# A change to a kernel

A Trainium2 kernel in raw Bass. Each change is traced through the code before it is run; then its result is given, and at the end why.

## The kernel

This version passes the check below. Parts that the changes do not touch are left out, as marked.

~~~python
from contextlib import ExitStack
import numpy as np
import concourse.bass as bass
from concourse import mybir
F32 = mybir.dt.float32
F32R = mybir.dt.float32r
BF16 = mybir.dt.bfloat16
I32 = mybir.dt.int32
ALU = mybir.AluOpType
ACT = mybir.ActivationFunctionType
AX_X = mybir.AxisListType.X
ds = bass.ds
# ... lines 13 to 16 left out
STEP = 4
# ... lines 18 to 25 left out
def gps_layer(nc, x, src, dst, edge_attr_20, edge_attr_3, edge_weight, W_in2f_s, W_in2f_v, Wf1, bf1, Wf2, bf2,
              W1_s, W1_v, W2_s, W2_v, Wq, Wk, Wv, Wo, bo, Ins_tk, gate_w, expert_w, expert_b, gamma_w, beta_w,
              rmod_w, out):
    N, D = x.shape
    E, R = edge_attr_20.shape
    C = W_in2f_s.shape[0]
    KD = D // P
    NB = 10
    NT = N // NB
# ... lines 35 to 48 left out
    STEPS = -(-RC1 // STEP)
    LOOPED = STEPS * STEP
    MSG = 8 * C
    Y0 = float(1.0 / np.sqrt(4.0 * np.pi))
    assert NB * NT == N and NT <= P and C == P and RC1 <= LOOPED <= NCOL and REM % 32 == 0 and OUT == D
# ... lines 54 to 60 left out
    with ctx:
# ... lines 62 to 67 left out
        PS = ctx.enter_context(nc.psum_tensor("PS", [P, 8, 512], F32))
        X = sb("X", [P, NB, D])
# ... lines 70 to 113 left out
        def r2(words):
            a = at[0]
            at[0] += words
            assert at[0] <= r2_words
            return R2[:, a:a + words]
        XTQ = r2(NB * KD * NT).rearrange("p (t k n) -> p t k n", t=NB, k=KD)
# ... lines 120 to 122 left out
        CHUNKS = -(-STEPS // CHUNK)
# ... lines 124 to 134 left out
        WQ = r2(KD * D).rearrange("p (k n) -> p k n", k=KD)
        MO = WQ
# ... lines 137 to 145 left out
        class Carve:
            def __init__(self, start=0):
                self.at = start
            def __call__(self, words):
                a = self.at
                self.at += words
                assert self.at <= r1_words, self.at
# ... lines 153 to 179 left out
        assert c1.at <= acc_at
# ... lines 181 to 190 left out
        assert X8 - 1 + ZW <= ZPAD
# ... lines 192 to 194 left out
        rows2 = c1(2 * D).rearrange("p (s n) -> p s n", s=2)
        gam_row, be_row = rows2[0:X8, 0, :], rows2[0:X8, 1, :]
        gamT = c1(KD * X8).rearrange("p (k e) -> p k e", k=KD)
        rmod = c1(KD * X8).rearrange("p (k e) -> p k e", k=KD)
        BSL = 2
        bslot = [R1[:, vn_at + n * KD * D:vn_at + (n + 1) * KD * D].rearrange("p (k n) -> p k n", k=KD)
                 for n in range(BSL)]
        assert BSL * KD <= NB
        bsum_at = [sorted_at, sorted_at + D, sorted_at + 2 * D, listed_at, listed_at + D, mi_at, mi_at + D, mi_at + 2 * D]
        assert sorted_at + 3 * D <= sorted_at + 5 * RC1 and listed_at + 2 * D <= listed_at + 2 * RC1 + 2 * SPARE * (NB + 1)
        bsum = [R1[:, w:w + D] for w in bsum_at]
        acc = R1[:, acc_at:r1_words]
        wf2_high = rounded("wf2_high", 0, [P, 4, C])
        wf2_low = rounded("wf2_low", D, [P, 4, C])
        c2 = Carve(2 * D)
        ST = c2(COLS * REC).rearrange("p (s r) -> p s r", r=REC)
        idxst = c2(COLS).bitcast(I32)
        hidden_at = c2.at
        h_high = rounded("h_high", c2.at, [P, 2, 512])
        h_low = rounded("h_low", c2.at + 1024, [P, 2, 512])
        c2(2048)
        wf1_parts = rounded("wf1_parts", c2.at, [P, P])
        c2(P)
        assert c1_early <= c2.at - P <= acc_at
        in_hidden = 4 * 512 // RC1
        mask_at = [hidden_at + b * RC1 if b < in_hidden else kn_at + (b - in_hidden) * RC1 for b in range(NB)]
        assert c1_early <= hidden_at and (NB - in_hidden) * RC1 <= 3 * D
        block_mask = [R1[:, w:w + RC1] for w in mask_at]
        RBS, GBS, MBS, OHS, PSS = 6, 5, 2, 3, 4
        GROWS, MROWS = 5, 7
        c3 = [r2_words + acc_at]
        def below(words):
            c3[0] -= words
            assert c3[0] >= 0
            return RR[:, c3[0]:c3[0] + words]
        GB = below(GBS * TPQ * GROWS * C).rearrange("p (s t k n) -> p s t k n", s=GBS, t=TPQ, k=GROWS)
        RB = below(RBS * TPQ * REC).rearrange("p (s t r) -> p s t r", s=RBS, t=TPQ)
        OH = below(OHS * TPQ * P).rearrange("p (s t n) -> p s t n", s=OHS, t=TPQ)
        MB = below(MBS * TPQ * MROWS * C).rearrange("p (s t k n) -> p s t k n", s=MBS, t=TPQ, k=MROWS)
        def record_slot(q):
            return RB[:, (q + 4) % RBS, 0:tiles_in(q)]
        def message_slot(q):
# ... lines 237 to 242 stand in the diff
            return max(MIX.index(u) for u in tiles_over) + 1
        class Late(Carve):
            def __call__(self, words):
                a = self.at
                self.at += words
                assert self.at <= r2_words + acc_at, self.at
                return RR[:, a:a + words]
        XGS, YBS = 4, 4
        c4 = Late()
        AT = c4(2 * 8 * P).rearrange("p (s k n) -> p s k n", s=2, k=8)
        comb_t = AT.rearrange("p s k n -> p (s k n)")[:, 0:NB * NT].rearrange("p (t n) -> p t n", t=NB)
        XS_at = c4.at
        S1 = c4(2 * 4 * P).rearrange("p (s k n) -> p s k n", s=2, k=4)
        sz = c4(2 * P).rearrange("p (s n) -> p s n", s=2)
        xT = c4(2 * KD * NT).rearrange("p (s k n) -> p s k n", s=2, k=KD)
        xs_high = rounded("slot_rows_high", XS_at, [P, 2, KD, P], r2_base)
        xs_low = rounded("slot_rows_low", XS_at + 2 * KD * P, [P, 2, KD, P], r2_base)
        assert XS_at + 4 * KD * P <= c4.at
        XF_at = c4.at
        XF = c4(NB * D).rearrange("p (t n) -> p t n", t=NB)
        XG = RR[:, XF_at:XF_at + XGS * D].rearrange("p (s n) -> p s n", s=XGS)
        YB = RR[:, XF_at + XGS * D:XF_at + (XGS + YBS) * D].rearrange("p (s n) -> p s n", s=YBS)
        assert XGS + YBS <= NB
        def per_tile(n):
            return c4(NB * n).rearrange("p (t e) -> p t e", t=NB)
        lg, prob, comb, rank, sel, place = [per_tile(X8) for _ in range(6)]
        pick = c4(2 * NB * X8).rearrange("p (k t e) -> p k t e", k=2, t=NB)
        picked = c4(2 * NB * X8).rearrange("p (k t e) -> p k t e", k=2, t=NB)
        cum = c4((NB + 1) * X8).rearrange("p (t e) -> p t e", e=X8)
        cmp_at = c4.at
        cmp_a = c4(3 * X8 * X8).rearrange("p (t a b) -> p t a b", a=X8, b=X8)
        cmp_b = c4(3 * X8 * X8).rearrange("p (t a b) -> p t a b", a=X8, b=X8)
        st1 = c4(16)[:, 0:NB]
        cgk = c4(2 * NB).rearrange("p (k t) -> p k t", k=2)
        rowf = c4(2 * NB).rearrange("p (k t) -> p k t", k=2)
        xrow = c4(2 * NB).bitcast(I32).rearrange("p (k t) -> p k t", k=2)
        yrow = c4(2 * NB).bitcast(I32).rearrange("p (k t) -> p k t", k=2)
        region0 = c4(X8)
        etot, eslot, eend, efirst, elast = [c4(X8) for _ in range(5)]
        own0, jump = c4(X8), c4(X8)
        MORE = SLOTS - X8
        slot_no, slot_pos, slot_e, slot_a, slot_b = [c4(MORE) for _ in range(5)]
        slot_cmp = c4(MORE * X8).rearrange("p (s e) -> p s e", e=X8)
        slot_x = RR[:, cmp_at:cmp_at + MORE * X8].rearrange("p (s e) -> p s e", e=X8)
        assert MORE * X8 <= 6 * X8 * X8
# ... lines 288 to 291 left out
        assert c4.at <= WH_at and WL_at + 3 * KD * OUT == r2_words + acc_at and KD * OUT == 2 * MSG
# ... lines 293 to 309 left out
        def landed(c):
            return 16 * STEP * len(range(c, STEPS, RING))
# ... lines 312 to 345 left out
        y_psum, mix_added = sem("mix_psum"), sem("mix_added")
# ... lines 347 to 364 left out
        acc_zero = sem("sums_zeroed")
# ... lines 366 to 380 left out
        logit_psum, logit_read = sem("logit_psum"), sem("logit_read")
        sel_ready, place_psum, rows_ready = sem("choice_ready"), sem("place_psum"), sem("rows_ready")
        tables = sem("row_tables_filled")
        dispatched = sem("tokens_dispatched")
        total_psum, slots_ready, yrows_ready = sem("expert_totals_psum"), sem("slots_ready"), sem("output_rows_ready")
        shift_ready, prob_exp = sem("logits_shifted"), sem("logits_exp")
        comb_ready, combT_psum, combT_ready = sem("combine_ready"), sem("combineT_psum"), sem("combineT_ready")
        bias_psum, bias_added = sem("expert_bias_psum"), sem("expert_bias_added")
        def slot_in(n):
            k = n % XGS
            if n < X8:
                return rec_in[k], 16 * (len(range(k, GROUPS, RBS)) + n // XGS + 1)
            return gathered[k], all_gathers(k) + 16 * len(range(X8 + k, n + 1, XGS))
        xg_psum, xs_ready = sem("slot_rowsT_psum"), sem("slot_rowsT_ready")
        xl_ready = sem("slot_rowsT_low_ready")
        eo_psum, yb_ready = sem("expert_psum"), sem("expert_rows_ready")
        y_out = [(beta_in[k], 16 * len([e for e in range(X8) if beta_slot(e) == k])) for k in range(BSL)]
        y_out += [(x_in[k], 32) for k in range(YBS - BSL)]
        YGS = RING + 1
        yg_in = [(scattered[k], landed(k)) for k in range(RING)]
        yg_in.append((gathered[XGS], all_gathers(XGS)))
        assert X8 % XGS == 0
        final = sem("token_rows_added")
        o_out = sem("output_stored")
        block = ctx.enter_context(nc.Block())
        row_parts = (slice(0, NT // 16 * 16), slice(NT // 16 * 16, NT))
        quads = [(t, min(4, NB - t)) for t in range(0, NB, 4)]
        batches = [(0, 3), (3, 3), (6, 2), (8, 2)]
        PLACED = [t0 + n - 1 + 3 for t0, n in batches]
        place_bank = [4 * (t % 2) + 1 for t in PLACED]
        total_bank = 7
        NODE_STEPS = PLACED[-1] + 1
        def logit_bank(t):
            return 4 * (t % 2)
        COUNT_TILE = 7
        TILE_STEP, PER = 3, 6
        CTX_STEP = TILE_STEP + PER * NB - 1
        WO_STEP = CTX_STEP + 2
        BETA_PER = 2
        early = 4
        beta_step = [CTX_STEP - PER * (early - n) for n in range(early)]
        beta_step += list(range(CTX_STEP, CTX_STEP + X8 * KD // BETA_PER - early))
# ... lines 423 to 428 stand in the diff
        ZERO_PARTS = NB
        assert BB_STEP < STEPS and WO_STEP + KD < BB_STEP
        SHIFT_SLOT, COMB_SLOT = X8, X8 + 4
        def w_bank(m, j):
            return 3 + (m * STEP + j) % 3
        def exists(i, c):
            return not isinstance(i, int) or RING * i + c < STEPS
        def columns_of(i, c):
            first = (i * RING + c) * STEP
            return slice(first, first + STEP) if isinstance(i, int) else ds(first, STEP)
        @block.sync
        def _(sp):
            xv = x.rearrange("(t p) d -> p t d", p=NT)
            def load_x(ts, s):
                for rows in row_parts:
                    sp.dma_start(X[rows, ts, :], xv[rows, ts, :]).then_inc(s, 16)
            def load_projection(dest, wt, s):
                sp.dma_start(dest[:, 0, :], wt[0:C, :]).then_inc(s, 16)
                sp.dma_start(dest[:, 1:KD, :], wt[C:D, :].rearrange("(c i) n -> c i n", i=3)).then_inc(s, 16)
            def load_features(k):
                first = k * CHUNK * STEP
                n = min(CHUNK * STEP, FULL - first)
                rows = edge_attr_20[0:P * FULL, :].rearrange("(p c) r -> p c r", p=P)
                sp.dma_start(Fe[:, k % 2, 0:n, :], rows[:, first:first + n, :]).then_inc(f_in[k % 2], 16)
                if k == CHUNKS - 1:
                    sp.dma_start(Fe[0:REM, k % 2, n, :], edge_attr_20[P * FULL:E, :]).then_inc(f_in[k % 2], 16)
            def blank_region(e):
                rows = xs_dram[e * REGION:(e + 1) * REGION, :].rearrange("(p c) d -> p c d", p=P)
                sp.dma_start(rows, blank.unsqueeze(1).to_broadcast([P, NB, D])).then_inc(regions_blank, 16)
            def load_beta(e):
                last = [b for b in range(e) if beta_slot(b) == beta_slot(e)]
                if last:
                    sp.wait_ge(beta_used, last[-1] + 1)
                else:
                    sp.wait_ge(ctx_psum, KD * (beta_slot(e) + 1))
                sp.dma_start(bslot[beta_slot(e)], beta_w[e].rearrange("(k p) n -> p k n", p=P))\
                    .then_inc(beta_in[beta_slot(e)], 16)
            load_x(slice(0, 2), x_in[0])
            sp.dma_start(wsv[:, 0, :], W_in2f_s).then_inc(wsv_in, 16)
            sp.dma_start(wsv[:, 1, :], W_in2f_v).then_inc(wsv_in, 16)
            load_projection(WV, Wv, wqkv_in[2])
            load_x(slice(2, NB), x_in[1])
# ... lines 471 to 491 left out
            for k in range(2, CHUNKS):
# ... lines 493 to 497 left out
                elif k == CHUNKS - 3:
                    load_beta(1)
                elif k == CHUNKS - 2:
# ... lines 501 to 513 left out
            for q in range(GROUPS):
# ... lines 515 to 520 left out
                if q == LATE_RECORDS:
                    sp.wait_ge(y_psum, NB)
# ... lines 523 to 547 left out
            for t in range(NB):
                sp.wait_ge(final, 2 * (t + 1))
                for rows in row_parts:
                    sp.dma_start(out[t * NT:(t + 1) * NT, :][rows, :], X[rows, t, :]).then_inc(o_out, 16)
# ... lines 552 to 555 left out
        def _(pool):
# ... lines 557 to 663 left out
            for m in range(STEPS):
                scatter(m // RING, m % RING)
                if m in spare_step:
                    spare_record(LOOPED + SPARE_FIRST + spare_step.index(m))
# ... lines 668 to 732 left out
        def _(act):
# ... lines 734 to 737 left out
            def moments_of(ts):
                for t in ts:
                    if t > 2:
                        act.wait_ge(moments, t - 2)
                    a.activation(b2_rows[0:NT, :], X[0:NT, t, :], ACT.Copy, scale=-1.0 / D,
                                 accum_out=mean[0:NT, t:t + 1]).then_inc(moments, 1)
                for t in ts:
# ... lines 745 to 747 left out
                    a.activation(bb[0:NT, :], X[0:NT, t, :], ACT.Square, bias=mean[0:NT, t:t + 1],
# ... lines 749 to 753 left out
            def evac_xT(t):
                act.wait_ge(xT_psum, t + 1)
                a.activation(XTQ[:, t, :, :].rearrange("p k n -> p (k n)"), PS[:, t % 2, 0:KD * NT], ACT.Copy)\
# ... lines 757 to 782 left out
            def copy_qT(t):
                act.wait_ge(qT_psum, t + 1)
                a.activation(XTQ[:, t, :, :].rearrange("p k n -> p (k n)"), PS[:, 6, 0:KD * NT], ACT.Copy)\
# ... lines 786 to 856 left out
            def filters(i, c):
                m = i * RING + c
                t, r = divmod(m - TILE_STEP, PER)
# ... lines 860 to 885 left out
            for m in range(STEPS):
                filters(m // RING, m % RING)
            def direction_products(q):
                act.wait_ge(g_ready, q + 1)
                for t in range(tiles_in(q)):
                    if q >= MBS:
                        act.wait_ge(summed, tiles(q - MBS) + t + 1)
                    else:
                        act.wait_ge(y_psum, mixed_before(q, t))
# ... lines 895 to 974 left out
        def _(dve):
# ... lines 976 to 981 left out
            def statistics(ts, part):
                dve.wait_ge(x_in[part], 32)
                for t in ts:
                    last = v.bn_stats(stats[0:NT, t, :], X[0:NT, t, :])
# ... lines 986 to 996 left out
            def normal(t):
                if t >= XNS:
                    dve.wait_ge(xT_psum, t - XNS + 1)
                v.tensor_scalar(XN[0:NT, t % XNS, :], X[0:NT, t, :], mean[0:NT, t:t + 1], rstd[0:NT, t:t + 1],
# ... lines 1001 to 1145 left out
            def low(i, c):
                m = i * RING + c
                h = c % 2
                dve.wait_ge(hh_ready, m + 1)
                if real((m - 1) * STEP):
                    dve.wait_ge(w_psum, (m - 1) * STEP)
                v.tensor_tensor(h_low[:, h, :], hT[:, h, :], h_high[:, h, :].bitcast(F32), ALU.subtract)\
                    .then_inc(hl_ready, 1)
            def column(i, c, j):
                m = i * RING + c
                dve.wait_ge(w_psum, m * STEP + j + 1)
                v.tensor_tensor(ST[:, c * STEP + j, 0:4 * C], PS[:, w_bank(m, j), :], b2_rows, ALU.add)\
                    .then_inc(w_dve, 1)
            def context_bias(k):
                dve.wait_ge(mo_psum, k + 1)
                if k == 0:
                    dve.wait_ge(bo_in, 16)
                v.scalar_tensor_tensor(MO[:, k, :], bo_b, 1.0 / HEADS, PS[:, 6, :], ALU.mult, ALU.add).then_inc(mo_ready, 1)
            def add_context(t):
                dve.wait_ge(ctx_psum, t + 1)
                for hh in range(2):
                    r, h = slice(hh * DH, (hh + 1) * DH), slice(hh * DH, (hh + 1) * DH)
                    last = v.tensor_tensor(ctxT[r, :, h], ctxT[r, :, h],
                                           PS[r, 7, :].rearrange("p (k n) -> p k n", k=KD)[:, :, h], ALU.add)
                last.then_inc(ctx_ready, 1)
            def mixing_weights():
                dve.wait_ge(w12_in, 16 * 5)
                v.tensor_scalar(w1s[:, :, :], w1s[:, :, :], float(1 / np.sqrt(2 * C)), None, ALU.mult)
                v.tensor_scalar(w1v[:, :, :], w1v[:, :, :], float(1 / np.sqrt(2 * C)), None, ALU.mult)
                v.tensor_scalar(w2s[:, :], w2s[:, :], float(1 / np.sqrt(C)), None, ALU.mult)
                v.tensor_scalar(w2v[:, :], w2v[:, :], float(1 / np.sqrt(C)), None, ALU.mult)
            def router_parts():
                dve.wait_ge(mi_psum, 1)
                step(v.tensor_scalar(mi, PS[:, 7, 0:KD], 1.0 / NI, None, ALU.mult))
                step(v.memset(one_row, 0.0))
                v.memset(one_row[:, X8 - 1:X8], 1.0)
                v.tensor_copy(mi_bc, mi.unsqueeze(2).to_broadcast([P, KD, P])).then_inc(z_ready, 1)
                v.tensor_copy(gamT, PS[:, 7, X8:(KD + 1) * X8].rearrange("p (k e) -> p k e", k=KD))\
                    .then_inc(gamT_ready, 1)
            def router_rows():
                dve.wait_ge(gam_psum, 1)
                v.tensor_copy(gam8, PS[:, 7, 0:X8])
                v.tensor_copy(rgam, PS[:, 7, 8:8 + X8])
# ... lines 1189 to 1195 stand in the diff
                slot = bslot[beta_slot(e)]
                for k in range(BETA_PER * p % KD, BETA_PER * p % KD + BETA_PER):
                    if k == 0:
                        dve.wait_ge(beta_in[beta_slot(e)], 16 * (beta_round(e) + 1))
                        last = v.tensor_scalar(bsum[e], slot[:, k, :], mi[:, k:k + 1], None, ALU.mult)
                    else:
                        last = v.scalar_tensor_tensor(bsum[e], slot[:, k, :], mi[:, k:k + 1], bsum[e], ALU.mult, ALU.add)
                    if k < KD - 1:
                        step(last)
                if k == KD - 1:
                    last.then_inc(beta_used, 1)
            def expert_rows():
                dve.wait_ge(beta_psum, X8)
                v.scalar_tensor_tensor(bb[0:X8, :], be_row, gcol[0:X8, :], PS[0:X8, 7, :], ALU.mult, ALU.add)\
                    .then_inc(router_ready, 1)
                dve.wait_ge(router_ready, 1)
            def group_offsets():
                step(v.tensor_copy(tA[:, 0:GROUPS], goff[:, :]))
                step(v.tensor_scalar(tB[:, 0:QUADS], tA[:, 0:QUADS], endg[:, 0:1], None, ALU.is_ge))
                for b in range(1, NB - 1):
                    step(v.scalar_tensor_tensor(tB[:, 0:QUADS], tA[:, 0:QUADS], endg[:, b:b + 1], tB[:, 0:QUADS],
                                                ALU.is_ge, ALU.add))
                step(v.tensor_scalar(tA[:, QUADS:GROUPS], tA[:, QUADS:GROUPS], -float(QUADS), None, ALU.add))
                step(v.tensor_scalar(tB[:, QUADS:GROUPS], tA[:, QUADS:GROUPS], endp[:, 0:1], None, ALU.is_ge))
                for b in range(1, NB - 1):
                    step(v.scalar_tensor_tensor(tB[:, QUADS:GROUPS], tA[:, QUADS:GROUPS], endp[:, b:b + 1],
                                                tB[:, QUADS:GROUPS], ALU.is_ge, ALU.add))
                step(v.tensor_scalar(goff[:, :], tB[:, 0:GROUPS], float(MSG), None, ALU.mult))
            def zero_sums(n):
                words = NB * MSG // ZERO_PARTS
                v.memset(acc[:, n * words:(n + 1) * words], 0.0).then_inc(acc_zero, 1)
            def filters(m):
                i, c = divmod(m, RING)
                t, r = divmod(m - TILE_STEP, PER)
                if m == 1:
                    router_parts()
                elif m == 2:
                    router_rows()
                elif m == GOFF_STEP:
                    group_offsets()
                elif m == BB_STEP:
                    expert_rows()
                stage(i, c)
                if exists(i, c + 2):
                    hidden(i, c + 2)
                if exists(i, c + 1):
                    low(i, c + 1)
                column(i, c, 1)
                if 1 <= t <= NB and r == 0:
                    add_context(t - 1)
                if 0 <= t < NB and r == 4:
                    normalise(KN[0:NT, t % 2, :], smk, k_exp, t, k_norm)
                if m + 5 == (CHUNKS - 2) * CHUNK - 1:
                    blank_features()
                if exists(i, c + 5):
                    stage_f_low(i, c + 5)
                column(i, c, 2)
                if 0 <= t < NB and r == 1:
                    shift(6, QW[0:NT, :], mxq, q_psum, t, q_shift)
                elif 0 <= t < NB and r == 2:
                    normalise(QW[0:NT, :], smq, q_exp, t, q_norm)
                elif 0 <= t < NB and r == 3:
                    shift(7, KN[0:NT, t % 2, :], mxk, k_psum, t, k_shift)
                if m in beta_step:
# ... lines 1260 to 1265 stand in the diff
            pair_places()
            hidden(0, 1)
            stage_f_low(0, 3)
            dve.wait_ge(b2_ready, 1)
            low(0, 0)
            stage_f_low(0, 4)
            dve.wait_ge(dirs_ready, 1)
            dve.wait_ge(v_psum, NB)
            for s in range(2):
                dve.wait_ge(tab_out[s], 32 * (NB // 2))
            for m in range(STEPS):
                filters(m)
            def scalar_parts(q):
                n = tiles_in(q)
                dve.wait_ge(rec_in[q % RBS], 16 * (q // RBS + 1))
                dve.wait_ge(gathered[q % GBS], gathers(q))
                gb = GB[:, q % GBS, 0:n]
                v.tensor_tensor(gb[:, :, 0:2, :].rearrange("p t k n -> p k t n"),
                                record_slot(q)[:, :, 0:2 * C].rearrange("p t (k n) -> p k t n", k=2),
                                gb[:, :, 1, :].unsqueeze(1).to_broadcast([P, 2, n, C]), ALU.mult).then_inc(g_ready, 1)
            def onehot_of(q, t):
                if t >= tiles_in(q):
                    return
                if q >= OHS and t == 0:
                    dve.wait_ge(summed, tiles(q - OHS + 1))
                rec = record_slot(q)[:, t, 4 * C:REC]
                v.tensor_scalar(OH[:, q % OHS, t, 0:NT], iota_f[:, 0:NT], rec[:, 3:4], rec[:, 5:6], ALU.is_equal,
                                ALU.mult).then_inc(onehot, 1)
            def dot_first(q):
                p = message_slot(q)
                dve.wait_ge(pc_ready, tiles(q + 1))
                v.tensor_tensor(p[:, :, 4, :], p[:, :, 4, :], p[:, :, 5, :], ALU.add).then_inc(dot_sum, 1)
            def dot_second(q):
                p = message_slot(q)
                dve.wait_ge(dot_sum, 2 * q + 1)
                v.tensor_tensor(p[:, :, 4, :], p[:, :, 4, :], p[:, :, 6, :], ALU.add).then_inc(dot_sum, 1)
            def message_d(q):
                n = tiles_in(q)
                vec = GB[:, q % GBS, 0:n, 2:5, :]
                v.tensor_tensor(vec, vec, record_slot(q)[:, :, 2 * C:3 * C].unsqueeze(2).to_broadcast([P, n, 3, C]),
                                ALU.mult).then_inc(d_ready, 1)
            def message_b(q):
                m = message_slot(q)
                dve.wait_ge(dot_sum, 2 * q + 2)
                if q >= MBS:
                    dve.wait_ge(summed, tiles(q - MBS + 1))
                v.tensor_tensor(m[:, :, 3, :], m[:, :, 4, :], record_slot(q)[:, :, 3 * C:4 * C], ALU.mult)\
                    .then_inc(b_ready, 1)
            def flush(q):
                word = dve.value_load(goff[0:1, q:q + 1], min_val=0, max_val=(NB - 1) * MSG)
                dve.wait_ge(summed, tiles(q + 1))
                if q:
                    dve.wait_ge(flushed, q)
                dst_ap = acc[0:NT, ds(word, MSG)]
                b = 2 * (q % PSS)
                v.tensor_tensor(dst_ap, dst_ap, PS[0:NT, b:b + 2, :].rearrange("p b n -> p (b n)"), ALU.add)\
# ... lines 1322 to 1339 stand in the diff
                        onehot_of(0, t)
                elif n == 7:
                    scalar_parts(1)
                    onehot_of(1, 0)
                elif n == 8:
                    dot_first(0)
                    dot_second(0)
                    message_d(0)
# ... lines 1348 to 1353 stand in the diff
                    scalar_parts(q)
                    onehot_of(q, 0)
                if old:
                    dot_first(q - 1)
                if q >= 3:
                    flush(q - 3)
                if old:
                    dot_second(q - 1)
                if new:
                    onehot_of(q, 1)
                if old:
                    message_d(q - 1)
                if new:
                    onehot_of(q, 2)
                if old:
                    message_b(q - 1)
                if new:
                    onehot_of(q, 3)
            def activate(t):
                dve.wait_ge(s_ln, t + 1)
                dve.wait_ge(v1_ready, t + 1)
                v.scalar_tensor_tensor(S1[:, t % 2, 0, 0:NT], PS[:, 4 * (t % 2) + 2, 0:NT], 0.0, sz[:, t % 2, 0:NT],
                                       ALU.max, ALU.add).then_inc(s_ready, 1)
            def add_gnn(t):
                gnn = PS[0:NT, 3, :]
                dve.wait_ge(g_psum, t + 1)
                v.tensor_tensor(X[0:NT, t, 0:C], X[0:NT, t, 0:C], gnn[:, 0:C], ALU.add)
                xi = X[0:NT, t, C:D].rearrange("p (c i) -> p c i", i=3)
                v.tensor_tensor(xi, xi, gnn[:, C:D].rearrange("p (i c) -> p c i", i=3), ALU.add).then_inc(x1_ready, 1)
                dve.wait_ge(x1_ready, t + 1)
                step(v.bn_stats(stats[0:NT, t, :], X[0:NT, t, :]))
                step(v.bn_aggr(aggr[0:NT, t, :], stats[0:NT, t, :]))
                v.tensor_scalar(var_eps[0:NT, t:t + 1], aggr[0:NT, t, 1:2], EPS, None, ALU.add).then_inc(var2_ready, 1)
            def normal2(t):
                dve.wait_ge(rstd2_ready, t + 1)
                v.tensor_scalar(XF[0:NT, t, :], X[0:NT, t, :], aggr[0:NT, t, 0:1], rstd[0:NT, t:t + 1], ALU.subtract,
                                ALU.mult).then_inc(xf_ready, 1)
            def read_logits(t):
                dve.wait_ge(logit_psum, t + 1)
                c = KD * NT
                v.tensor_tensor(lg[0:NT, t, :], PS[0:NT, logit_bank(t), c:c + X8], rgam[0:NT, :], ALU.add)\
                    .then_inc(logit_read, 1)
            def choose(b):
# ... lines 1397 to 1498 left out
            def add_bias(t):
                dve.wait_ge(bias_psum, t + 1)
                v.tensor_tensor(X[0:NT, t, :], X[0:NT, t, :], PS[0:NT, 4 + t % 4, :], ALU.add).then_inc(bias_added, 1)
            def add_rows(t):
                dve.wait_ge(yg_in[t % YGS][0], yg_in[t % YGS][1] + 32 * (t // YGS + 1))
                dve.wait_ge(bias_added, t + 1)
                for k in range(2):
                    if k:
                        dve.wait_ge(final, 2 * t + 1)
                    v.scalar_tensor_tensor(X[0:NT, t, :], YG[0:NT, t, k, :], cgk[0:NT, k, t:t + 1], X[0:NT, t, :],
# ... lines 1509 to 1528 left out
            for n in range(SLOTS):
# ... lines 1530 to 1532 left out
                elif n == SHIFT_SLOT - 1:
                    shifted_logits()
                elif n == SHIFT_SLOT:
                    output_rows()
                elif n == SHIFT_SLOT + 2:
# ... lines 1538 to 1545 left out
        def _(pe):
            te = nc.tensor
            idn = ident[0:NT, 0:NT]
            pe.wait_ge(consts, 1)
            def transpose_x(t):
# ... lines 1551 to 1553 left out
                for k in range(KD):
                    src_ap = XN[0:NT, t % XNS, 0:C] if k == 0 else XN[0:NT, t % XNS, C + k - 1:D:3]
                    last = te.transpose(PS[:, t % 2, k * NT:(k + 1) * NT], src_ap, idn)
# ... lines 1557 to 1559 left out
            for t in range(NB):
# ... lines 1561 to 1567 left out
                for k in range(KD):
                    last = te.matmul(PS[0:NT, 2, k * C:(k + 1) * C], XTQ[:, t, k, :], wsv[:, min(k, 1), :],
# ... lines 1570 to 1575 left out
                elif t >= 2:
                    pe.wait_ge(v_ready, t - 1)
                for k in range(KD):
                    last = te.matmul(PS[0:NT, 3 + t % 2, :], XTQ[:, t, k, :], WV[:, k, :], start=(k == 0),
                                     stop=(k == KD - 1))
                last.then_inc(v_psum, 1)
                if t == COUNT_TILE:
                    pe.wait_ge(counts_ready, NB)
                    te.matmul(PS[:, 7, 0:NB], ltri[:, :], cnt, start=True, stop=True)
                    te.matmul(PS[:, 7, NB:2 * NB], ones[:, 0:P], cnt, start=True, stop=True).then_inc(counts_psum, 1)
# ... lines 1586 to 1589 left out
            def query(t, k):
                if k == 0 and t == 0:
                    pe.wait_ge(wqkv_in[0], 32)
                elif k == 0:
                    pe.wait_ge(qT_ready, t)
                last = te.matmul(PS[0:NT, 6, :], XTQ[:, t, k, :], WQ[:, k, :], start=(k == 0), stop=(k == KD - 1))
                if k == KD - 1:
                    last.then_inc(q_psum, 1)
            def key(t, k):
                if k == 0 and t == 0:
                    pe.wait_ge(wqkv_in[1], 32)
                    pe.wait_ge(gam_read, 1)
                elif k == 0:
                    pe.wait_ge(ctx_ready, t)
                last = te.matmul(PS[0:NT, 7, :], XTQ[:, t, k, :], WK[:, k, :], start=(k == 0), stop=(k == KD - 1))
                if k == KD - 1:
                    last.then_inc(k_psum, 1)
            def query_transposes(t):
                pe.wait_ge(q_norm, t + 1)
                for k in range(KD):
                    last = te.transpose(PS[:, 6, k * NT:(k + 1) * NT], QW[0:NT, k * P:(k + 1) * P], idn)
                last.then_inc(qT_psum, 1)
            def context(t):
                pe.wait_ge(k_norm, t + 1)
                for k in range(KD):
                    last = te.matmul(PS[:, 7, k * P:(k + 1) * P], VN[0:NT, t, k * P:(k + 1) * P],
                                     KN[0:NT, t % 2, k * P:(k + 1) * P], start=True, stop=True)
                last.then_inc(ctx_psum, 1)
            def context_wo(k):
                if k == 0:
                    pe.wait_ge(wo_in, 16)
                    pe.wait_ge(ctx_ready, NB)
                    pe.wait_ge(qT_ready, NB)
                else:
                    pe.wait_ge(mo_ready, k)
                te.matmul(PS[:, 6, :], ctxT[:, k, :], wo[:, k, :], start=True, stop=True).then_inc(mo_psum, 1)
            def router_inputs():
                pe.wait_ge(ffn_small_in, 64)
                for k in range(KD):
                    te.matmul(PS[:, 7, k:k + 1], ins_sb[:, k * P:(k + 1) * P], ones[0:NI, 0:1], start=True, stop=True)
                for k in range(KD):
                    last = te.transpose(PS[:, 7, (k + 1) * X8:(k + 2) * X8], gam_row[:, k * P:(k + 1) * P],
                                        ident[0:X8, 0:X8])
                last.then_inc(mi_psum, 1)
            def router_gamma():
                pe.wait_ge(z_ready, 1)
                pe.wait_ge(gamT_ready, 1)
                for lo, w in ((0, gamT), (8, rmod)):
                    for k in range(KD):
                        te.matmul(PS[:, 7, lo:lo + X8], mi_bc[:, k, :], w[:, k, :], start=(k == 0), stop=(k == KD - 1))
                for k in range(KD):
# ... lines 1641 to 1656 stand in the diff
                pe.wait_ge(beta_used, e + 1)
                te.matmul(PS[0:ZW, 7, :], one_row[:, X8 - 1 - e:X8 - 1 - e + ZW], bsum[e], start=(e == 0),
                          stop=(e == X8 - 1)).then_inc(beta_psum, 1)
            def transposes(i, c):
                m = i * RING + c
                pe.wait_ge(f_staged, m + 1)
                if real(m):
                    pe.wait_ge(fT_ready, m)
                for j in range(STEP):
                    last = te.matmul(PS[:, 0, j * P:(j + 1) * P], Fst[:, c % 2, j, :], ident_r[:, :], start=True, stop=True)
                last.then_inc(f_used, 1)
            def layer1(i, c):
                m = i * RING + c
                pe.wait_ge(fT_ready, m + 1)
                if real(m - 1):
                    pe.wait_ge(h_ready, m - 1)
                te.matmul(PS[:, 1 + c % 2, :], wf1_parts[:, :], fT[:, c % 2, :], start=True, stop=True)\
                    .then_inc(z_psum, 1)
            pe.wait_ge(w_rounded, 5)
            te.matmul(PS[:, 3, :], ones2[:, :], b2hl[:, :], start=True, stop=True).then_inc(b2_psum, 1)
            transposes(0, 0)
            transposes(0, 1)
            pe.wait_ge(wf2_l, 1)
            layer1(0, 0)
            layer1(0, 1)
            transposes(0, 2)
            transposes(0, 3)
            layer1(0, 2)
            pe.wait_ge(b2_ready, 1)
            pe.wait_ge(wf2_l, 2)
            def layer2(i, c, j):
                m = i * RING + c
                if j == 0:
                    pe.wait_ge(hl_ready, m + 1)
                column = m * STEP + j - 3
                if column >= 0 and column % STEP == 0:
                    pe.wait_ge(w_act, column // STEP + 1)
                elif column >= 0:
                    pe.wait_ge(w_dve, column // STEP * (STEP - 1) + column % STEP)
                edges = slice(j * P, (j + 1) * P)
                if j == 0:
                    te.matmul(PS[:, w_bank(m, 0), :], ones2[:, :], b2hl[:, :], start=True, stop=False)
                for part, weights in ((h_high, wf2_high), (h_high, wf2_low), (h_low, wf2_high)):
                    last = te.matmul(PS[:, w_bank(m, j), :], part[:, c % 2, edges],
                                     weights[:, :, :].rearrange("p k n -> p (k n)"),
                                     start=(j > 0 and weights is wf2_high and part is h_high), stop=part is h_low)
                last.then_inc(w_psum, 1)
            def beside(m, j):
                t, r = divmod(m - TILE_STEP, PER)
                if m == 0 and j == 3:
                    router_inputs()
                elif m == 1 and j == 3:
                    router_gamma()
                elif 0 <= t < NB and r == 0 and j in (1, 2):
                    query(t, j - 1)
                elif 0 <= t < NB and r == 1 and j in (0, 2):
                    query(t, 2 + j // 2)
                elif 0 <= t < NB and r == 2 and j in (1, 3):
                    key(t, j // 2)
                elif 0 <= t < NB and r == 3 and j in (0, 2):
                    key(t, 2 + j // 2)
                elif 0 <= t < NB and r == 4 and j == 2:
                    query_transposes(t)
                elif 0 <= t < NB and r == PER - 1 and j == 2:
                    context(t)
                elif WO_STEP <= m < WO_STEP + KD and j == 0:
# ... lines 1723 to 1728 stand in the diff
                beside(m, 0)
                if exists(i, c + 3):
                    layer1(i, c + 3)
                layer2(i, c, 1)
                beside(m, 1)
                if exists(i, c + 4):
                    transposes(i, c + 4)
                layer2(i, c, 2)
                beside(m, 2)
                layer2(i, c, 3)
# ... lines 1739 to 1746 stand in the diff
            pe.wait_ge(w_dve, STEPS * (STEP - 1))
            def sums(q):
                b = 2 * (q % PSS)
                n = tiles_in(q)
                pe.wait_ge(onehot, tiles(q + 1))
                pe.wait_ge(d_ready, q + 1)
                if q >= PSS:
                    pe.wait_ge(flushed, q - PSS + 1)
                elif q == PSS - 1:
                    pe.wait_ge(mix_added, NB)
                for t in range(n):
                    te.matmul(PS[0:NT, b, :], OH[:, q % OHS, t, 0:NT],
                              GB[:, q % GBS, t, 1:5, :].rearrange("p k n -> p (k n)"),
                              start=(t == 0), stop=(t == n - 1))
                pe.wait_ge(b_ready, q + 1)
                for t in range(n):
                    te.matmul(PS[0:NT, b + 1, :], OH[:, q % OHS, t, 0:NT],
                              message_slot(q)[:, t, 0:4, :].rearrange("p k n -> p (k n)"),
                              start=(t == 0), stop=(t == n - 1)).then_inc(summed, 1)
            for q in range(GROUPS):
                sums(q)
            def transpose_sums(t):
                if t >= 2:
                    pe.wait_ge(aT_ready, t - 1)
                if t >= 6:
                    pe.wait_ge(logit_read, t - 5)
                if t - 4 in PLACED:
                    pe.wait_ge(rows_ready, PLACED.index(t - 4) + 1)
                for k in range(8):
                    last = te.transpose(PS[:, 4 * (t % 2) + k // 4, (k % 4) * NT:(k % 4 + 1) * NT],
                                        acc[0:NT, t * MSG + k * C:t * MSG + (k + 1) * C], idn)
                last.then_inc(aT_psum, 1)
            def first_mixing(t):
                h, bank = t % 2, 4 * (t % 2) + 2
                pe.wait_ge(aT_ready, t + 1)
                if t >= 2:
                    pe.wait_ge(s_ready, t - 1)
                    pe.wait_ge(v1_ready, t - 1)
                for k in range(2):
                    te.matmul(PS[:, bank, 0:NT], w1s[:, k, :], AT[:, h, 7 * k, 0:NT], start=(k == 0), stop=(k == 1))
                for k in range(2):
                    last = te.matmul(PS[:, bank, NT:4 * NT].rearrange("p (k n) -> p k n", n=NT), w1v[:, k, :],
                                     AT[:, h, 4 - 3 * k:7 - 3 * k, 0:NT], start=(k == 0), stop=(k == 1))
                last.then_inc(sv_psum, 1)
            def second_mixing(t):
# ... lines 1792 to 1796 left out
                for k in range(4):
                    last = te.matmul(PS[0:NT, 3, k * C:(k + 1) * C], S1[:, h, k, 0:NT],
                                     w2v[:, :] if k else w2s[:, :], start=True, stop=True)
                last.then_inc(g_psum, 1)
            def transpose_xf(t):
# ... lines 1802 to 1804 left out
                for k in range(KD):
                    last = te.transpose(PS[:, 7, k * NT:(k + 1) * NT], XF[0:NT, t, k * P:(k + 1) * P], idn)
                last.then_inc(xfT_psum, 1)
            def router_logits(t):
# ... lines 1809 to 1813 left out
                for k in range(KD):
                    last = te.matmul(PS[0:NT, logit_bank(t), c:c + X8], xT[:, t % 2, k, :], gate[:, k, :],
                                     start=(k == 0), stop=(k == KD - 1))
                last.then_inc(logit_psum, 1)
            def earlier_choices(b):
# ... lines 1819 to 1824 left out
                te.matmul(PS[0:NT, place_bank[b], 0:n * X8], ltri[0:NT, 0:NT], chosen, start=True, stop=False)
                te.matmul(PS[0:NT, place_bank[b], 0:n * X8], ones[0:NT, 0:NT], passed, start=False, stop=True)\
                    .then_inc(place_psum, 1)
                if b == len(batches) - 1:
                    pe.wait_ge(xT_copied, NB)
                    te.matmul(PS[:, total_bank, 0:X8], ones[0:NT, 0:P], cum[0:NT, NB, :], start=True, stop=True)\
# ... lines 1831 to 1849 left out
            def slot_transposes(n):
# ... lines 1851 to 1853 left out
                for k in range(KD):
                    last = te.transpose(PS[:, n % 2, k * P:(k + 1) * P], XG[:, n % XGS, k * P:(k + 1) * P], ident[:, :])
                last.then_inc(xg_psum, 1)
            def slot_product(n):
# ... lines 1858 to 1868 left out
                for j, (x, w, k) in enumerate(terms):
                    if j == 0:
                        pe.wait_ge(xs_ready, n + 1)
                    elif j == 2 * KD:
                        pe.wait_ge(xl_ready, n + 1)
                    last = te.matmul(PS[:, 2 + n % 2, :], x[:, n % 2, k, :], w[:, k, :], start=(j == 0),
# ... lines 1875 to 1877 left out
            for n in range(SLOTS):
# ... lines 1879 to 1881 left out
                if n == COMB_SLOT:
                    pe.wait_ge(comb_ready, 1)
                    for u in range(NB):
                        last = te.transpose(PS[0:X8, 4 + u // 4, (u % 4) * NT:(u % 4 + 1) * NT], comb[0:NT, u, :], idn)
# ... lines 1886 to 1888 left out
            for t in range(NB):
                if t >= 4:
                    pe.wait_ge(bias_added, t - 3)
                te.matmul(PS[0:NT, 4 + t % 4, :], comb_t[0:X8, t, :], bb[0:X8, :], start=True, stop=True)\
# ... lines 1893 to 1910 left out
~~~

## The check

Each version is built for the chip and then run in the instruction-level simulator with its race detector on. The run must end, and the outputs must be finite and agree with the reference within bounds. A version can fail by a data race, a semaphore race, a deadlock, NaN or inf, wrong values, a read of memory that it has not written, or a refusal by the build. The simulator fills memory that was never written with NaN and refuses most reads of bytes that still belong to an earlier tile.

## Change 1, to the kernel above

~~~diff
--- before.py
+++ after.py
@@ -237,6 +237,9 @@
             return MB[:, (q + 1) % MBS, 0:tiles_in(q)]
         MIX = [(t + 7) % NB for t in range(NB)]
         LATE_RECORDS = 4
+        DEALT = 4
+        def mix_bank(n):
+            return 6 if n < DEALT else 6 + n % 2
         def mixed_before(q, t):
             freed = (t + 1) * MROWS * C - 1 if (q + 1) % MBS == 0 else NB * KD * NT - 1
             tiles_over = [u for u in range(NB) if u * KD * NT <= freed and (u + 1) * KD * NT > (q + 1) % MBS * TPQ * MROWS * C]
@@ -423,6 +426,9 @@
         unit_step = [max(beta_step[(e + 1) * KD // BETA_PER - 1] + 2, CTX_STEP + 2 + e) for e in range(X8)]
         BB_STEP = unit_step[-1] + 1
         GOFF_STEP = WO_STEP + 1
+        MIX_STEP = WO_STEP + KD + 2
+        assert MIX_STEP + 2 * DEALT < STEPS
+        mix_turn = [(2 * n + d, j) for n in range(DEALT) for d, j in ((0, 3), (1, 0), (1, 1), (1, 3))]
         SPARE_FIRST = 9
         spare_step = [10 * (n + 1) for n in range(NCOL - LOOPED - SPARE_FIRST)]
         assert spare_step[-1] < STEPS
@@ -1189,7 +1195,7 @@
                 v.tensor_copy(gcol[0:X8, :], PS[0:X8, 7, 16:17]).then_inc(gam_read, 1)
             def add_mix(n):
                 dve.wait_ge(y_psum, n + 1)
-                v.tensor_tensor(X[0:NT, MIX[n], :], X[0:NT, MIX[n], :], PS[0:NT, 6 + n % 2, :], ALU.add)\
+                v.tensor_tensor(X[0:NT, MIX[n], :], X[0:NT, MIX[n], :], PS[0:NT, mix_bank(n), :], ALU.add)\
                     .then_inc(mix_added, 1)
             def beta_parts(p):
                 e = BETA_PER * p // KD
@@ -1260,6 +1266,8 @@
                     beta_parts(beta_step.index(m))
                 if WO_STEP <= m < WO_STEP + KD:
                     context_bias(m - WO_STEP)
+                if m >= MIX_STEP + 2 and (m - MIX_STEP) % 2 == 0 and m <= MIX_STEP + 2 * DEALT:
+                    add_mix((m - MIX_STEP) // 2 - 1)
                 column(i, c, 3)
             stage_f_low(0, 2)
             hidden(0, 0)
@@ -1322,18 +1330,17 @@
                     .then_inc(flushed, 1)
             mixing_weights()
             zero_sums(0)
-            for n in range(NB):
-                if n < 4:
-                    zero_sums(2 * n + 1)
-                    zero_sums(2 * n + 2)
-                elif n == 4:
+            for n in range(DEALT, NB):
+                if n < DEALT + 4:
+                    zero_sums(2 * (n - DEALT) + 1)
+                    zero_sums(2 * (n - DEALT) + 2)
+                elif n == DEALT + 4:
                     zero_sums(ZERO_PARTS - 1)
                 add_mix(n)
-                if n == 4:
+                if n == DEALT:
                     for c in range(RING):
                         dve.wait_ge(scattered[c], landed(c))
                     dve.wait_ge(empty_scattered, 16 * (NCOL - LOOPED))
-                    dve.wait_ge(acc_zero, ZERO_PARTS)
                 elif n == 6:
                     scalar_parts(0)
                     for t in range(TPQ):
@@ -1348,6 +1355,7 @@
                     message_b(0)
             for t in range(1, TPQ):
                 onehot_of(1, t)
+            dve.wait_ge(acc_zero, ZERO_PARTS)
             for q in range(2, GROUPS + 3):
                 new, old = q < GROUPS, q <= GROUPS
                 if new:
@@ -1641,16 +1649,20 @@
                     last = te.matmul(PS[0:X8, 7, 16:17], gamT[:, k, :], mi[:, k:k + 1], start=(k == 0),
                                      stop=(k == KD - 1))
                 last.then_inc(gam_psum, 1)
-            def mix(n):
-                if n == 0:
+            def mix(n, ks):
+                if n == 0 and ks[0] == 0:
                     pe.wait_ge(mo_ready, KD)
+                if n == DEALT + 1 - DEALT % 2:
                     pe.wait_ge(router_ready, 1)
-                if n >= 2:
+                if 0 < n <= DEALT and ks[0] == 0:
+                    pe.wait_ge(mix_added, n)
+                elif n > DEALT + 1:
                     pe.wait_ge(mix_added, n - 1)
-                for k in range(KD):
-                    last = te.matmul(PS[0:NT, 6 + n % 2, :], XTQ[:, MIX[n], k, :], MO[:, k, :], start=(k == 0),
+                for k in ks:
+                    last = te.matmul(PS[0:NT, mix_bank(n), :], XTQ[:, MIX[n], k, :], MO[:, k, :], start=(k == 0),
                                      stop=(k == KD - 1))
-                last.then_inc(y_psum, 1)
+                if ks[-1] == KD - 1:
+                    last.then_inc(y_psum, 1)
             def beta(e):
                 if e == 0:
                     pe.wait_ge(ctx_ready, NB)
@@ -1723,6 +1735,9 @@
                     context_wo(m - WO_STEP)
                 elif m in unit_step and j == 2:
                     beta(unit_step.index(m))
+                elif MIX_STEP <= m < MIX_STEP + 2 * DEALT and (m - MIX_STEP, j) in mix_turn:
+                    n, k = divmod(mix_turn.index((m - MIX_STEP, j)), KD)
+                    mix(n, (k,))
             def filters(m):
                 i, c = divmod(m, RING)
                 layer2(i, c, 0)
@@ -1739,8 +1754,8 @@
                 beside(m, 3)
             for m in range(STEPS):
                 filters(m)
-            for n in range(NB):
-                mix(n)
+            for n in range(DEALT, NB):
+                mix(n, range(KD))
             pe.wait_ge(h_ready, STEPS)
             pe.wait_ge(fT_ready, STEPS)
             pe.wait_ge(w_act, STEPS)
~~~

### Trace

1. The diff, hunk by hunk.
- `DEALT = 4` and `mix_bank(n)`: bank 6 for n < 4, otherwise 6 + n % 2.
- `MIX_STEP`, an assertion on `STEPS`, and the table `mix_turn` of (step offset, j).
- `add_mix` reads `mix_bank(n)`.
- Vector `filters(m)` gains `add_mix` before `column(i, c, 3)`.
- The Vector tail loop runs n = 4..9, `zero_sums` is re-indexed, and the `acc_zero` wait moves behind the loop.
- `mix(n, ks)`: partial products, with changed waits on `mo_ready`, `router_ready` and `mix_added`.
- `beside` gains a mix branch, and the PE tail runs n = 4..9.

2. Constants. KD = 4 follows from KD*OUT == 2*MSG, MSG = 8*C and C = 128. X8 is taken as 8, which fits the columns 0, 8 and 16 of bank 7. CTX_STEP = 3 + 60 - 1 = 62 and WO_STEP = 64. `beta_step` = 38, 44, 50, 56, 62..73. `unit_step` is then 64, 65, 66, 67, 69, 71, 73, 75, and BB_STEP = 76. MIX_STEP = 64 + 4 + 2 = 70. The new assertion needs 78 < STEPS, while the old one needs 76 < STEPS. The size of E is not printed, so a refusal at STEPS = 77 or 78 cannot be excluded from the lines. `DEALT` looks fitted to the bound, and no printed line contradicts it.

3. Are all products dealt exactly once? `mix_turn` holds (2n,3), (2n+1,0), (2n+1,1), (2n+1,3), which is 16 entries. `divmod(index, KD)` gives n = 0..3 and k = 0..3. For n = 0: step 70 j 3, then step 71 j 0, 1, 3. For n = 3: step 76 j 3, then step 77 j 0, 1, 3. Do earlier branches shadow any of them? At m = 70, t = (70-3)//6 = 11, so the query, key and context branches are off. The `context_wo` branch ends at m = 67. `beta` uses j == 2, which no mix entry uses. All 16 are issued.

4. Vector side: m = 72, 74, 76, 78 gives (m-70)//2 - 1 = 0, 1, 2, 3. With STEPS > 78 the last one runs. The tail takes 4..9. The increments of `y_psum` and `mix_added` both total 10, and each semaphore shows increments from one engine in the printed lines, in n order. `then_inc(y_psum, 1)` sits under `ks[-1] == KD - 1`, so once per n for both (k,) and range(4).

5. Does splitting the accumulation over steps damage bank 6? The Trainium skill's PSUM page says a first matmul clears the written bits of its own bank over the quadrants written. Between k = 0 and k = 3 the PE issues `layer2` into banks 3..5, `transposes` into 0, `layer1` into 1 and 2, and `beta` into 7. None touches bank 6. Only k = 0 has start set. The open group in bank 7 (`beta`, e = 0..7) is likewise untouched, because mixes 0..3 stay in bank 6.

6. Bank 6 reuse, trip by trip.
- n = 0 waits `mo_ready` 4. Those increments are attached to the `context_bias` operations, which read bank 6 and write `MO`, so both the old bank contents and the new `MO` are covered.
- n = 1, 2, 3 wait `mix_added` 1, 2, 3 at k = 0, after the previous read of bank 6.
- n = 4 (`ks[0] == 0`, n <= DEALT) waits `mix_added` 4, then writes bank 6.
- n = 5 writes bank 7. The condition `n == DEALT + 1 - DEALT % 2` gives 5, so it waits `router_ready` 1, attached to the `expert_rows` read of bank 7.
- n = 6 waits `mix_added` 5, which is the read of n = 4 in bank 6. n = 7 waits 6, the read of n = 5 in bank 7. n = 9 waits 8, the read of n = 7.
Every Vector read waits `y_psum` n + 1 first. No collision in bank 6 or 7. `sums(3)`, using banks 6 and 7, still waits `mix_added` NB.

7. Can the new waits close a cycle? At m = 72 the PE issues `layer2(72, 3)`, then waits `mix_added` 1. The Vector reaches `add_mix(0)` in step 72 after `hidden` 74, `low` 73, `column` 1, `stage_f_low` 77, `column` 2 and `beta_parts(14)`. `low(73)` waits `w_psum` 288, which is everything through step 71. `column` 2 needs `layer2(72, 2)`, already issued. `layer1(74)` was issued in PE step 71, and `transposes(75)` in step 71. `beta_parts` waits on a load released by `beta_used`, a Vector increment. `add_mix(0)` needs `y_psum` 1, from step 71 j 3. Without the change, `layer2(73, 1)` already needed `w_dve` 72*3 + 2, the same `column` 2, and `layer2(73, 0)` already needed `low(73)`. The new wait is only slightly earlier, behind nothing the PE still owes. The bodies of `stage` and `stage_f_low` and the ScalarE filters are left out.
Last trip: `add_mix(3)` at 78 needs `y_psum` 4, from step 77. PE `mix(4)` after the loop needs `mix_added` 4. The `expert_rows` at 76 needs `beta_psum` 8, from step 75 j 2. This closes.

8. Operands of the early mixes. `MIX` = 7, 8, 9, 0 for n = 0..3. `XTQ` tiles are last written by `copy_qT`. `context_wo(0)` waits `qT_ready` NB on the PE before step 70, so the reads are ordered. `X[0:NT, MIX[n], :]` is read in the printed lines by the statistics, moments and `normal`, all feeding the projections finished before `v_psum` NB, which the Vector waits before its filters. Writing X at step 72 overlaps no printed reader.

9. Does anyone use `y_psum` as evidence that all filter steps are over? Previously `y_psum` >= 1 implied that; now 1..4 do not. `direction_products` waits `mixed_before(q, t)`, which can be as low as 3 or so, and writes message slots over R2. Before that it waits `g_ready` q + 1. `g_ready` 1 comes from `scalar_parts(0)` at n == 6, after `add_mix(6)` waited `y_psum` 7, and `mix(6)` is issued after the PE loop. MATMULs complete in program order per the Trainium skill's TensorE page, so all filters are done. The sync queue waits `y_psum` NB, unchanged. Other waits, if any, stand in left-out lines.

10. Zeroing: part 0 before the loop; n = 4..7 gives 1,2 / 3,4 / 5,6 / 7,8; n = 8 gives 9. Ten parts, ten increments. Part 3 used to follow `y_psum` 1 and now follows `y_psum` 5, so it is no less ordered against the PE. Is `acc` read before the moved wait? The branches at n = 6..8 touch GB, RB, OH and message slots, all carved below `acc_at`. The first `flush(0)` is at q = 3, after `dve.wait_ge(acc_zero, ZERO_PARTS)`. Could that wait starve? All ten memsets precede it on the same queue.

11. The waits on `scattered` and `empty_scattered` moved from old n == 4 to n == DEALT, the same n, still ahead of `scalar_parts(0)`.

12. Weighing. No fault is found. The riskiest new access is the PE writing bank 6 at step 72 j 3 after the Vector read of n = 0; `if 0 < n <= DEALT and ks[0] == 0: pe.wait_ge(mix_added, n)` closes it. What remains is the unseen value of STEPS and left-out waits on `acc_zero` or `y_psum`. The forecast is a pass.

Verdict before the run: it passes the check (chance of passing: 88 in 100).

### Result

The version passed the check. It also gave the right result on a Trainium2 chip.

## Why change 1 passed

A near version deadlocked:

~~~text
DeadlockException: Deadlock detected!
simulate(): machine quiescent with 12 timeline(s) still parked — deadlock:
  Core 0: DVE waits for PE, PE waits for DVE.
  Core 0: DVE is stuck at I-9832 (TensorTensor, kernel.py:1162): filter_psum (Sem184) is 290 and must be >= 291. PE I-15882 (Matmult, kernel.py:1711) would add 1, but comes 8 instructions after I-15872, where PE is stuck; 25 more instructions would add to it.
  Core 0: PE is stuck at I-15872 (Matmult, kernel.py:1661): mix_added (Sem162) is 0 and must be >= 1. DVE I-9841 (TensorTensor, kernel.py:1197) would add 1, but comes 5 instructions after I-9832, where DVE is stuck; 9 more instructions would add to it.
[cut]
~~~

From that version to this one:

~~~diff
--- before.py
+++ after.py
@@ -429,4 +429,5 @@
         MIX_STEP = WO_STEP + KD + 2
         assert MIX_STEP + 2 * DEALT < STEPS
+        mix_turn = [(2 * n + d, j) for n in range(DEALT) for d, j in ((0, 3), (1, 0), (1, 1), (1, 3))]
         SPARE_FIRST = 9
         spare_step = [10 * (n + 1) for n in range(NCOL - LOOPED - SPARE_FIRST)]
@@ -1266,7 +1267,7 @@
                 if WO_STEP <= m < WO_STEP + KD:
                     context_bias(m - WO_STEP)
-                column(i, c, 3)
                 if m >= MIX_STEP + 2 and (m - MIX_STEP) % 2 == 0 and m <= MIX_STEP + 2 * DEALT:
                     add_mix((m - MIX_STEP) // 2 - 1)
+                column(i, c, 3)
             stage_f_low(0, 2)
             hidden(0, 0)
@@ -1735,7 +1736,7 @@
                 elif m in unit_step and j == 2:
                     beta(unit_step.index(m))
-                elif MIX_STEP <= m < MIX_STEP + 2 * DEALT and j in (1, 3):
-                    n, second = divmod(m - MIX_STEP, 2)
-                    mix(n, (2 * second + j // 2,))
+                elif MIX_STEP <= m < MIX_STEP + 2 * DEALT and (m - MIX_STEP, j) in mix_turn:
+                    n, k = divmod(mix_turn.index((m - MIX_STEP, j)), KD)
+                    mix(n, (k,))
             def filters(m):
                 i, c = divmod(m, RING)
~~~

The easiest place to break is PE step 72, where `mix(1, (0,))` waits `mix_added` 1. That increment comes only from `add_mix(0)`, which stands in Vector step 72 behind `column(i, c, 2)`. Each engine runs its own list in order, so the PE must issue everything that column needs before it waits.

The near version dealt products at `j in (1, 3)`, so `mix(1, (0,))` stood at m = 72, j = 1, before `layer2(i, c, 2)`. Its run shows the result. `filter_psum`, evidently `w_psum`, is 290 = 72*4 + 2. DVE needs 291, which is the `layer2(i, c, 2)` product, and its TensorTensor is `column(72, 2)`. PE I-15872 waits for `mix_added` 1 ahead of I-15882, which would supply 291.

`mix_turn` puts k = 0 at offset (2n, 3), after `layer2(i, c, 3)`. `w_psum` can then reach 292, column 2 can run, `add_mix(0)` follows it, and column 3 comes after that. Turns 2 and 3 repeat this at steps 74 and 76.

The earlier place of `add_mix` alone would not cure the cycle, because it still follows column 2; this is from the code, not run. The rule comes from the code and the message: an in-order engine must not wait on a value whose producer sits behind its own later work. Bank 6 reuse rests on the same `mix_added` waits.

The trace in hindsight. The forecast was right. Step 7 decided it: at step 72 the PE has issued `layer2(72, 2)` and `layer2(72, 3)` before waiting for `mix_added` 1, and `low(73)` asks only for 288. Step 6 closed the reuse of bank 6. The doubt of step 2 about STEPS is settled: the build passed, so 78 < STEPS. The near message agrees, since 290 + 1 + 25 = 316 = 79*4. Step 7 left the bodies of `stage`, `stage_f_low` and the ScalarE filters open, and step 9 left other `y_psum` waits open; the simulator pass shows none of them failed there. The value 8 for X8 in step 2 was inferred, not printed.

To carry over. When work that waits on another engine is dealt into a software pipeline, count at the first waiting turn whether every product that the other engine needs before its answering increment has already been issued ahead of the wait, down to the sub-step j.
